# A change to a kernel

A Trainium2 kernel in Tile. Each change is traced through the code before it is run; then its result is given, and at the end why.

## The inputs

From the reference program:

~~~python
kernel_name = 'mk_adaln_attn_ffn_d2_seqx_r4_6bc801'
~~~

The reference program's inputs, by name, type and shape:

~~~text
x: float32 [2, 1024, 256]
itok_B_0_6: int32 [2]
itok_B_0_7: int32 [2]
itok_Sx32_0_1023: int32 [1024, 32]
condB_uprev: float32 [2]
itok_B_0_8: int32 [2]
mask_SxS_bk0: bool [1024, 1024]
mask_Sx32_bk1: bool [1024, 32]
L0_cond_down_w: float32 [8, 256, 128]
L0_cond_down_b: float32 [8, 128]
L0_cond_up_w: float32 [8, 128, 256]
L0_cond_up_b: float32 [8, 256]
L0_cond_ln_g: float32 [8, 256]
L0_cond_ln_b: float32 [8, 256]
L0_attn_key: float32 [4, 256, 256]
L0_attn_value: float32 [4, 256, 256]
L0_attn_time_maa_x: float32 [256]
L0_attn_time_maa_w: float32 [256]
L0_attn_time_maa_k: float32 [256]
L0_attn_time_maa_v: float32 [256]
L0_attn_time_maa_r: float32 [256]
L0_attn_time_maa_w1: float32 [256, 128]
L0_attn_time_maa_w2: float32 [4, 32, 256]
L0_attn_time_decay: float32 [256]
L0_attn_time_decay_w1: float32 [256, 64]
L0_attn_time_decay_w2: float32 [64, 256]
L0_attn_time_faaaa: float32 [4, 64]
L0_attn_W_r: float32 [256, 256]
L0_attn_W_k: float32 [256, 256]
L0_attn_W_v: float32 [256, 256]
L0_attn_W_o: float32 [256, 256]
L0_attn_ln_w: float32 [256]
L0_attn_ln_b: float32 [256]
L0_cond2_W1: float32 [256, 1024]
L0_cond2_b1: float32 [1024]
L0_cond2_W2: float32 [1024, 192]
L0_cond2_b2: float32 [192]
L0_cond2_We: float32 [8, 1024, 64]
L0_cond2_be: float32 [8, 64]
L0_ffn_Wg: float32 [256, 8]
L0_ffn_W1: float32 [8, 256, 1024]
L0_ffn_b1: float32 [8, 1024]
L0_ffn_W2: float32 [8, 1024, 256]
L0_ffn_b2: float32 [8, 256]
L1_cond_Wq: float32 [256, 256]
L1_cond_bq: float32 [256]
L1_cond_Wk: float32 [256, 256]
L1_cond_bk: float32 [256]
L1_cond_Wv: float32 [256, 256]
L1_cond_bv: float32 [256]
L1_cond_Wo: float32 [256, 256]
L1_cond_bo: float32 [256]
L1_attn_Wq: float32 [256, 16, 64]
L1_attn_Wk: float32 [256, 16, 64]
L1_attn_Wv: float32 [256, 16, 64]
L1_attn_Wo: float32 [16, 64, 256]
L1_cond2_W1: float32 [10, 256, 64]
L1_cond2_b1: float32 [10, 64]
L1_cond2_W2: float32 [10, 64, 256]
L1_cond2_b2: float32 [10, 256]
L1_cond2_gamma: float32 [10, 256]
L1_cond2_beta: float32 [10, 256]
L1_ffn_W_r: float32 [256, 256]
L1_ffn_W_k: float32 [256, 256]
L1_ffn_W_v: float32 [256, 256]
L1_ffn_mu_r: float32 [256]
L1_ffn_mu_k: float32 [256]
~~~

## The kernel

This version passes the check below. Parts that the changes do not touch are left out, as marked.

~~~python
from contextlib import ExitStack
import concourse.bass as bass
import concourse.tile as tile
from concourse import mybir
from concourse.ap import dram_disjoint_views
from concourse.masks import make_identity
from concourse._compat import with_exitstack
F32 = mybir.dt.float32
I32 = mybir.dt.int32
U8 = mybir.dt.uint8
AF = mybir.ActivationFunctionType
ALU = mybir.AluOpType
AX = mybir.AxisListType
PSUM = bass.MemoryType.PSUM
DRAM = bass.MemoryType.DRAM
P = 128
B = 2
S = 1024
T = B * S
C = 256
CK = 512
NCK = T // CK
NBLK = T // P
E = 8
CAP = 512
NSLOT = E * CAP
NEAR = 256
BIG = 1.0e30
VEC_W = dict(
    maa_x=2, maa_w=2, maa_k=2, maa_v=2, maa_r=2, td=2, u=2, lnw=2, lnb=2,
    c2b1=8, c2b2=2, mb1=64, bq=2, bk=2, odd=2, bv=2, bo=2, mur=2, muk=2,
)
VEC_AT = {}
_at = 0
for _n, _w in VEC_W.items():
    VEC_AT[_n] = (_at, _at + _w)
    _at += _w
NVEC = _at
def cols(widths):
    at, out = 0, {}
    for n, w in widths:
# ... lines 42 to 53 stand in the diff
    def vec(self, name, i=0, n=1):
        a, _ = VEC_AT[name]
        return self.vecs[:, a + i : a + i + n]
def staggered(items, *steps):
    for i in range(len(items) + len(steps) - 1):
        for j, step in enumerate(steps):
            if 0 <= i - j < len(items):
                step(items[i - j])
def part(t, table, name, c=None):
    a, b = table[name]
    v = t[:, a:b]
    return v if c is None else v.rearrange("p (c n) -> p c n", c=c)
def setup(k, ctx):
    nc, tc, ins = k.nc, k.tc, k.ins
# ... lines 68 to 79 stand in the diff
    nc.vector.memset(k.avg, 1.0 / C)
    k.avg64 = cp.tile([P, P], F32, name="avg64")
    nc.vector.memset(k.avg64, 0.0)
    for h in range(2):
        nc.vector.memset(k.avg64[64 * h : 64 * h + 64, 64 * h : 64 * h + 64], 1.0 / 64)
    k.ones = cp.tile([P, P], F32, name="ones")
    nc.vector.memset(k.ones, 1.0)
    k.eps = {}
# ... lines 88 to 97 stand in the diff
def load_cond2_0(k, pool):
    nc, ins = k.nc, k.ins
    k.c2w1 = pool.tile([P, 2, 1024], F32, name="c2w1")
    nc.sync.dma_start(out=k.c2w1, in_=ins["c2w1"])
    k.c2w2, k.c2b2 = [], []
    for b in range(B):
        i = nc.sync.value_load(ins["ids"][0:1, 2 + b : 3 + b], min_val=0, max_val=7)
        w = pool.tile([P, 8, C], F32, name=f"c2w2_{b}")
        nc.sync.dma_start(out=w[:, :, 0:192], in_=ins["c2w2"])
        nc.sync.dma_start(out=w[:, :, 192:256], in_=ins["c2we"][bass.ds(i, 1)].rearrange("o p k f -> p (o k) f"))
        v = pool.tile([P, 2], F32, name=f"c2b2_{b}")
        nc.vector.tensor_copy(v[:, 0:1], k.vec("c2b2", 0))
        nc.vector.tensor_copy(v[0:64, 1:2], k.vec("c2b2", 1)[0:64])
        nc.sync.dma_start(out=v[64:128, 1:2], in_=ins["c2be"][bass.ds(i, 1)].rearrange("o p f -> p (o f)"))
        k.c2w2.append(w)
        k.c2b2.append(v)
def load_late(k, pool):
    nc, ins = k.nc, k.ins
    k.wf = pool.tile([P, NWF], F32, name="wf")
    nc.sync.dma_start(out=k.wf, in_=ins["wf"])
    k.d2 = []
    for b in range(B):
        i = nc.sync.value_load(ins["ids"][0:1, 4 + b : 5 + b], min_val=0, max_val=9)
# ... lines 121 to 209 stand in the diff
        k.nc.vector.tensor_copy(q[:, :, 0:1], it["prev"]["q"][:, :, CK : CK + 1])
    else:
        k.nc.vector.memset(q[:, :, 0:1], 0.0)
    yield from adapter_steps(k, sp, pp, x, it["ch"], q[:, :, 1:], tables, names, hid)
def together(order, **steps):
    for i in order:
        if i in steps:
            next(steps[i])
def tmix_in(k, x, r, kk, w, v):
    nc, tc = k.nc, k.tc
    wa = k.wa
    w1 = part(wa, WA, "w1", 2)
    W = {n: part(wa, WA, n, 2) for n in "rkv"}
    dw1 = part(wa, WA, "dw1", 2)
    w2 = part(wa, WA, "w2")
    dw2 = part(wa, WA, "dw2")
    with (
        tiles(tc, name="mxs", bufs=1) as sp,
# ... lines 228 to 233 stand in the diff
            return adapted(k, sp, ap, x, it, (k.d0, D0), ("wd", "wu", "bd", "bu"), P)
        def mix(it):
            cur = it["q"][:, :, 1:]
            xx = sp.tile([P, 2, CK], F32, name="xx", bufs=2)
            nc.vector.tensor_sub(xx, it["q"][:, :, 0:CK], cur)
            xm = sp.tile([P, 2, CK], F32, name="xm")
            for c in range(2):
                nc.vector.scalar_tensor_tensor(
                    xm[:, c, :], xx[:, c, :], k.vec("maa_x", c), cur[:, c, :], ALU.mult, ALU.add
                )
            pm = ap.tile([P, CK], F32, name="pa")
            for c in range(2):
                nc.tensor.matmul(pm, lhsT=w1[:, c, :], rhs=xm[:, c, :], start=c == 0, stop=c == 1)
            m = sp.tile([P, CK], F32, name="m")
            nc.scalar.activation(m, pm, AF.Tanh)
            mixed = it["mixed"] = {n: sp.tile([P, 2, CK], F32, name=f"x{n}", bufs=2) for n in "wkvr"}
            yield
            for c in range(2):
                pf = [bank(f) for f in range(4)]
                for f in range(4):
                    fs = slice(f * 32, f * 32 + 32)
                    nc.tensor.matmul(pf[f], lhsT=w2[fs, c * P : (c + 1) * P], rhs=m[fs, :], start=True, stop=True)
                for f, n in enumerate("wkvr"):
                    t = mixed[n][:, c, :]
                    nc.vector.scalar_tensor_tensor(t, pf[f], k.vec(f"maa_{n}", c), xx[:, c, :], ALU.add, ALU.mult)
                    nc.gpsimd.tensor_add(t, t, cur[:, c, :])
                yield
        def project(it):
            b, l0 = it["ch"] // 2, (it["ch"] % 2) * CK
# ... lines 263 to 271 stand in the diff
                    pr = bank(at + c)
                    for i in range(2):
                        nc.tensor.matmul(
                            pr, lhsT=W[n][:, i, c * P : (c + 1) * P], rhs=mixed[n][:, i, :], start=i == 0, stop=i == 1
# ... lines 276 to 286 stand in the diff
                pv = bank(2 + j // 2, (P, 2, C))
                for jj in range(2):
                    for i in range(2):
                        nc.tensor.matmul(
                            pv[:, jj, :],
                            lhsT=mixed["v"][:, i, (j + jj) * P : (j + jj + 1) * P],
                            rhs=W["v"][:, i, :],
                            start=i == 0,
                            stop=i == 1,
                        )
                blk = (b * S + l0) // P + j
                nc.scalar.copy(v[:, blk : blk + 2, :], pv)
                yield
        its = [dict(ch=ch) for ch in range(NCK)]
        for i in range(NCK + 2):
            steps = {}
            for n, at, step in (("a", i, adapt), ("m", i - 1, mix), ("p", i - 2, project)):
# ... lines 304 to 310 stand in the diff
    M = NC - 1
    H = P // 2
    halves = [slice(i * H, i * H + H) for i in range(2)]
    with (
        tiles(tc, name="wka", bufs=1) as ap,
        tiles(tc, name="wks", bufs=2) as sp,
        tiles(tc, name="wkp", bufs=1, space=PSUM) as pp,
        tiles(tc, name="wkq", bufs=1, space=PSUM) as qp,
    ):
        eye = ap.tile([P, H], F32, name="eye")
        nc.vector.tensor_add(eye, k.ident[:, 0:H], k.ident[:, H:P])
        A = [ap.tile([P, 2, 2, NC, P], F32, name=f"A{b}") for b in range(B)]
        tot = [w[b].rearrange("p c t -> p (c t)") for b in range(B)]
        for b in range(B):
            nc.gpsimd.memset(A[b][halves[1], :, :, :, H:P].rearrange("p a c n t -> p (a c n) t"), 0.0)
        def scores(b, rr, take):
            ps = [pp.tile([P, 2, NC, H], F32, name=f"sc{par}") for par in range(2)]
            for c in range(2):
                for ck in range(NC):
                    for half in range(2):
                        ts = slice(ck * P + half * H, ck * P + (half + 1) * H)
                        for par in range(2):
                            nc.tensor.matmul(
                                ps[par][halves[half], c, ck, :],
                                lhsT=kk[b][halves[par], c, ts],
                                rhs=rr[halves[par], c, ts],
# ... lines 337 to 341 left out
        def decay(b, l):
# ... lines 343 to 345 left out
            kv = kk[b].rearrange("p c (n two h) -> p (c n) two h", two=2, h=h)
            rv = r[b].rearrange("p c (n two h) -> p (c n) two h", two=2, h=h)
            nc.gpsimd.tensor_mul(kv[:, :, 0, :], kv[:, :, 0, :], t2[:, :, 1].unsqueeze(2).to_broadcast([P, n, h]))
            nc.vector.tensor_mul(rv[:, :, 1, :], rv[:, :, 1, :], t2[:, :, 0].unsqueeze(2).to_broadcast([P, n, h]))
# ... lines 350 to 352 left out
        def last(b):
            ps = [pp.tile([P, 2, NC, H], F32, name=f"sc{par}") for par in range(2)]
            for c in range(2):
                for ck in range(NC):
                    for par in range(2):
                        nc.tensor.matmul(
                            ps[par][halves[0], c, ck, :],
                            lhsT=kk[b][halves[par], c, ck * P : ck * P + H],
# ... lines 361 to 370 left out
        def states(b):
            kt = sp.tile([P, NC, C], F32, name="ru")
            for n in range(0, M, 2):
                e = min(n + 2, M)
                pk = qp.tile([P, 2, C], F32, name="pk")
                for ck in range(n, e):
                    for c in range(2):
                        nc.tensor.transpose(
                            pk[:, ck - n, c * P : (c + 1) * P], kk[b][:, c, ck * P : (ck + 1) * P], k.ident
                        )
                nc.scalar.copy(kt[:, n:e, :], pk[:, 0 : e - n, :])
            td = sp.tile([P, 2, H, M], F32, name="td")
            nc.gpsimd.memset(td, 0.0)
            nc.vector.tensor_copy(
                td[:, :, :, 1:M],
                tot[b].rearrange("p (c n) -> p c n", c=2)[:, :, 1:M].unsqueeze(2).to_broadcast([P, 2, H, M - 1]),
            )
            pd = sp.tile([P, S], F32, name="tot0")[:, 0 : 2 * H * M].rearrange("p (c j n) -> p c j n", c=2, j=H)
            for c in range(2):
# ... lines 390 to 400 left out
                nc.scalar.copy(pd[:, c], pu[:, 0:M, :].rearrange("p n j -> p j n"))
            st = sp.tile([P, 2, H, M], F32, name="st")
            flat = [t.rearrange("p c j n -> p (c j n)") for t in (st, td, pd)]
            nc.vector.tensor_tensor_scan(flat[0], flat[1], flat[2], 0.0, ALU.mult, ALU.add)
            return st
        def output(b, st):
            for n in range(0, NC, 2):
                py = [qp.tile([P, 2, 2, 2, H], F32, name=f"py{half}") for half in range(2)]
                for c in range(2):
                    for i in range(2):
                        ck = n + i
                        for par in range(2):
                            o = c * P + par * H
                            for half, hs in enumerate(halves):
                                nc.tensor.matmul(
                                    py[half][halves[par], c, i].rearrange("p a t -> p (a t)"),
                                    lhsT=v[hs, b * NC + ck, o : o + H],
                                    rhs=A[b][hs, par, c, ck, :],
# ... lines 419 to 422 left out
                        for own in range(2 if ck else 0):
                            for half, hs in enumerate(halves):
                                at = half if own == 0 else 1 - half
                                nc.tensor.matmul(
                                    py[half][hs, c, i, own],
                                    lhsT=st[hs, c, :, ck - 1],
                                    rhs=r[b][hs, c, ck * P + at * H : ck * P + (at + 1) * H],
# ... lines 430 to 434 left out
                for a in range(2):
                    t = sp.tile([P, 2, 2, H], F32, name="half")
                    nc.scalar.copy(t, py[0][:, :, :, a])
                    nc.vector.tensor_add(yv[:, :, :, a], t, py[1][:, :, :, 1 - a])
        for b in range(B):
            ru = sp.tile([P, 2, S], F32, name="ru")
            for c in range(2):
                nc.scalar.activation(ru[:, c, :], r[b][:, c, :], AF.Copy, scale=k.vec("u", c))
            scores(b, ru, lambda d, ps: nc.vector.tensor_mul(d, ps, eye.unsqueeze(1).to_broadcast([P, 2 * NC, H])))
        for l in range(6):
            h = 1 << l
            for b in range(B):
                def take(d, ps):
                    dv, pv = (t.rearrange("p g (n two h) -> p g n two h", two=2, h=h)[:, :, :, 1, :] for t in (d, ps))
                    m = k.lvl[:, l].rearrange("p g (n h) -> p g n h", h=h)
                    nc.vector.copy_predicated(dv, m, pv)
                scores(b, r[b], take)
                decay(b, l)
        for b in range(B):
            last(b)
        for b in range(B):
            output(b, states(b))
def tmix_out(k, y, x):
    nc, tc = k.nc, k.tc
    wo = part(k.wa, WA, "o", 2)
    with tiles(tc, name="gos", bufs=2) as sp, tiles(tc, name="gop", bufs=2, space=PSUM) as pp:
        for ch in range(NCK):
            ts = slice(ch * CK, (ch + 1) * CK)
            yn = sp.tile([P, 2, CK], F32, name="yn")
            def emit(c, d, rr):
# ... lines 465 to 472 stand in the diff
                    nc.tensor.matmul(
                        po, lhsT=wo[:, i, c * P : (c + 1) * P], rhs=yn[:, i, :], start=i == 0, stop=i == 1
                    )
                nc.vector.tensor_add(x[:, c, ts], x[:, c, ts], po)
C2CK = [(0, 4), (4, 4), (8, 4), (12, 3), (15, 1)]
def cond2_0(k, x, o, choose, place):
    nc, tc = k.nc, k.tc
    with (
        tiles(tc, name="c2s", bufs=2) as sp,
        tiles(tc, name="c2p", bufs=3, space=PSUM) as pp,
        tiles(tc, name="c2q", bufs=2, space=PSUM) as qp,
    ):
        end = len(C2CK) - 1
        for ch, (b0, nb) in enumerate(C2CK):
            b = b0 * P // S
            n = nb * P
            ts = slice(b0 * P, b0 * P + n)
            h = sp.tile([P, 8, CK], F32, name="h")
            for m in range(8):
                ph = pp.tile([P, CK], F32, name="ph")
                for c in range(2):
                    nc.tensor.matmul(
                        ph[:, 0:n], lhsT=k.c2w1[:, c, m * P : (m + 1) * P], rhs=x[:, c, ts], start=c == 0, stop=c == 1
                    )
                nc.scalar.activation(h[:, m, 0:n], ph[:, 0:n], AF.Gelu, bias=k.vec("c2b1", m))
            if 0 < ch < end:
                place(ch - 1)
            for c in range(2):
# ... lines 501 to 509 left out
                nc.vector.tensor_scalar_add(o[:, c, ts], po[:, 0:n], k.c2b2[b][:, c : c + 1])
# ... lines 511 to 514 left out
def to_tokens(k, pp, src, blk, name):
    nc = k.nc
    pt = pp.tile([P, C], F32, name=name)
    for c in range(2):
        nc.tensor.transpose(pt[:, c * P : (c + 1) * P], src[:, c, blk * P : (blk + 1) * P], k.ident)
    return pt
class Route:
    def __init__(self, k, c2, xs, rp, rt, pp, qp):
        nc = k.nc
        self.k, self.c2, self.rp, self.rt, self.pp, self.qp = k, c2, rp, rt, pp, qp
        nb = CK // P
        self.rows = dram_disjoint_views(xs[:], 2 * NBLK)
        self.ct = rt.tile([P, NBLK, C], F32, name="ct")
        self.L = rt.tile([P, NBLK, E], F32, name="L")
        self.top = rt.tile([P, NBLK], F32, name="top")
        self.oh = [rt.tile([P, n, 2, E], F32, name=f"oh{ch}") for ch, (_, n) in enumerate(C2CK)]
        self.cum = rt.tile([P, NBLK, E], F32, name="cum")
        self.at = rt.tile([P, NBLK, 2], F32, name="at")
# ... lines 533 to 541 left out
        def iota(name, shape, pattern, base, channel):
            t = rt.tile(shape, F32, name=name)
# ... lines 544 to 548 left out
        self.base = [
            iota("base0", [P, nb, E], [[0, nb], [CAP, E]], -1, 0),
            iota("base1", [P, nb, E], [[0, nb], [CAP, E]], NSLOT + CAP, 0),
        ]
        self.own = iota("own", [P, NBLK, 2], [[-P, NBLK], [-T, 2]], -2 * NSLOT, -1)
        self.slot = iota("slot", [P, CAP // P], [[P, CAP // P]], 0, 1)
    def choose(self, ch):
        k = self.k
        nc = k.nc
        wg = part(k.wf, WF, "g", 2)
        b0, nb = C2CK[ch]
        N3 = [P, nb, E]
        bs = slice(b0, b0 + nb)
        pl = self.pp.tile([P, CK // P, E], F32, name="pl")[:, 0:nb]
        for j in range(nb):
            t0 = (b0 + j) * P
            for c in range(2):
                nc.tensor.matmul(
                    pl[:, j, :], lhsT=self.c2[:, c, t0 : t0 + P], rhs=wg[:, c, :], start=c == 0, stop=c == 1
# ... lines 568 to 572 left out
        for kk in range(2):
            if kk == 0:
# ... lines 575 to 577 left out
            nc.vector.reduce_max(mx, left, axis=AX.X)
            cand = self.rt.tile([P, CK // P, E], F32, name="cand", bufs=2)[:, 0:nb]
            nc.vector.tensor_tensor(cand, left, mx.unsqueeze(2).to_broadcast(N3), ALU.is_equal)
            nc.vector.scalar_tensor_tensor(cand, cand, -16.0, self.ie[:, 0:nb], ALU.mult, ALU.add)
            first = self.rt.tile([P, CK // P], F32, name="first", bufs=2)[:, 0:nb]
            nc.vector.tensor_reduce(first, cand, axis=AX.X, op=ALU.min)
            o = self.oh[ch][:, :, kk]
            nc.vector.tensor_tensor(o, cand, first.unsqueeze(2).to_broadcast(N3), ALU.is_equal)
            if kk == 0:
                left = self.rt.tile([P, CK // P, E], F32, name="left", bufs=2)[:, 0:nb]
                nc.vector.scalar_tensor_tensor(left, o, -BIG, L, ALU.mult, ALU.add)
    def place(self, ch):
        k = self.k
        nc = k.nc
        b0, nb = C2CK[ch]
        bs = slice(b0, b0 + nb)
# ... lines 594 to 598 left out
        for j, (j0, r) in enumerate(terms):
            n = nb - j0
            nc.tensor.matmul(
                cum[:, j0:], lhsT=k.ones, rhs=r.to_broadcast([P, n, 2, E]), start=False, stop=j == len(terms) - 1,
# ... lines 603 to 605 left out
        nc.vector.scalar_tensor_tensor(keep, cum, float(CAP), oh, ALU.is_le, ALU.mult)
# ... lines 607 to 610 left out
        at, kept = self.at[:, bs], self.kept[:, bs]
        nc.vector.reduce_sum(kept, keep, axis=AX.X)
        nc.vector.reduce_sum(at, slot, axis=AX.X)
# ... lines 614 to 616 left out
        for kk in range(2):
# ... lines 618 to 656 left out
        nc.vector.reduce_sum(den, ex, axis=AX.X)
# ... lines 658 to 663 left out
        for kk in range(2):
# ... lines 665 to 674 left out
        for ch, (b0, nb) in enumerate(C2CK):
# ... lines 676 to 680 left out
        for kk in range(2):
# ... lines 682 to 687 left out
def load_counts(k, pool):
    nc, ins = k.nc, k.ins
    k.idx = pool.tile([P, 8, 32], F32, name="idx")
    with tiles(k.tc, name="ldc", bufs=1) as lp:
# ... lines 692 to 714 left out
def load_expert(k, wp, e):
    nc, ins = k.nc, k.ins
    w1 = wp.tile([P, 2, 1024], F32, name="w1")
    nc.sync.dma_start(out=w1, in_=ins["mw1"][e])
    w2 = wp.tile([P, 8, C], F32, name="w2")
    nc.sync.dma_start(out=w2, in_=ins["mw2"][e])
    return w1, w2
def moe(k, xs, ys, wp, loaded):
    nc, tc, ins = k.nc, k.tc, k.ins
    with (
        tiles(tc, name="mos", bufs=2) as sp,
        tiles(tc, name="moc", bufs=1) as cp,
        tiles(tc, name="mop", bufs=2, space=PSUM) as pp,
    ):
        b2 = cp.tile([P, E * C], F32, name="b2")
        nc.sync.dma_start(out=b2, in_=ins["mb2"].to_broadcast([P, E * C]))
        for e in range(E):
            w1, w2 = loaded[e]
# ... lines 733 to 765 left out
def combine(k, x, ys):
    nc, tc = k.nc, k.tc
    with tiles(tc, name="mog", bufs=4) as gp, tiles(tc, name="moq", bufs=2, space=PSUM) as pp:
        for b4 in range(NCK):
# ... lines 770 to 788 left out
            for c in range(2):
                ts = slice(b4 * CK, (b4 + 1) * CK)
                nc.vector.tensor_add(x[:, c, ts], x[:, c, ts], po[c])
def load_cond1(k, pool):
    nc, ins = k.nc, k.ins
# ... lines 794 to 804 left out
    nc.scalar.activation(lam, u, AF.Exp, scale=-5.0)
    nc.vector.tensor_scalar_mul(lam, lam, 10.0)
    k.sel = pool.tile([P, B], F32, name="sel")
# ... lines 808 to 818 left out
    with tiles(k.tc, name="farp", bufs=1, space=PSUM) as pp:
# ... lines 820 to 822 left out
def cond1_project(k, x, b, pp, qT, kT, v, keys):
# ... lines 824 to 827 left out
    for t0 in range(0, S, CK):
# ... lines 829 to 851 left out
    for j in range(0, keys // P, 2):
        pv = pp.tile([P, 2, C], F32, name="pv")
        for jj in range(2):
            t0 = b * S + (j + jj) * P
# ... lines 856 to 863 left out
def cond1_divide(k, sp, tp, aU, aT, qs):
# ... lines 865 to 874 left out
    def back():
        pb = tp.tile([P, 4, P], F32, name="pa")
# ... lines 877 to 882 left out
def cond1_output(k, b, o, aT, pp, name):
    nc = k.nc
    wo = part(k.w1c, W1C, "o", 2)
    def step(half, c):
        ts = slice(b * S + half * CK, b * S + (half + 1) * CK)
# ... lines 888 to 893 left out
def cond1_near(k, x, o, ys):
    nc, tc = k.nc, k.tc
    nkb = NEAR // P
    with tiles(tc, name="l1r", bufs=2) as rp:
        its = []
        with tiles(tc, name="l1a", bufs=2, space=PSUM) as pp:
# ... lines 900 to 910 left out
        ):
# ... lines 912 to 925 left out
            def weights(it, half):
                b, q0, g = it["at"]
                for i in (2 * half, 2 * half + 1):
                    pe = sp.tile([P, 2, NEAR], F32, name="pe", bufs=10)
                    for j in range(2):
                        nm = sp.tile([P, 1], F32, name="nm", bufs=4)
# ... lines 932 to 999 left out
    with tiles(tc, name="l1r", bufs=1) as rp:
# ... lines 1001 to 1004 left out
        with tiles(tc, name="l1a", bufs=4, space=PSUM) as pp:
# ... lines 1006 to 1012 left out
        with tiles(tc, name="l1o", bufs=4, space=PSUM) as pp:
            for step in cond1_output(k, b, o, aT, pp, "po"):
                step()
def cond1_heads(k, b, qT, kT, v, aT, sp, pp, tp):
    nc, ins = k.nc, k.ins
    state = {}
    def scores(it):
# ... lines 1020 to 1025 left out
            t = state["bias", qb] = sp.tile([P, S], F32, name="bias")
# ... lines 1027 to 1042 left out
        for i in range(2):
            pe = sp.tile([P, S], F32, name="pe", bufs=4)
            nm = sp.tile([P, 1], F32, name="nm")
# ... lines 1046 to 1099 left out
def attn1(k, ci, x):
# ... lines 1101 to 1105 left out
    with tiles(tc, name="a1r", bufs=1) as rp, tiles(tc, name="a1s", bufs=2) as sp:
# ... lines 1107 to 1132 left out
        for b in range(B):
# ... lines 1134 to 1143 left out
            with tiles(tc, name="a1a", bufs=3, space=PSUM) as pp:
                for m in range(8):
                    ms = slice(m * P, (m + 1) * P)
                    for half in range(2):
                        ts = slice(b * S + half * CK, b * S + (half + 1) * CK)
# ... lines 1149 to 1158 left out
                for half in range(2):
                    hs = slice(half * CK, (half + 1) * CK)
                    for j in range(NB):
                        pv = pp.tile([P, CK], F32, name="pv")
                        t0 = b * S + j * P
                        for c in range(2):
                            nc.tensor.matmul(
                                pv, lhsT=ci[:, c, t0 : t0 + P], rhs=wv[:, c, hs], start=c == 0, stop=c == 1
# ... lines 1167 to 1171 left out
                    pv = pp.tile([P, CK], F32, name="pv")
                    for c in range(2):
                        nc.tensor.matmul(pv[0:G], lhsT=g[:, c, :], rhs=wv[:, c, hs], start=c == 0, stop=c == 1)
                    nc.vector.tensor_copy(sv[0:G, hs], pv[0:G])
# ... lines 1176 to 1180 left out
def attn1_heads(k, b, x, ci, kT, v, sk, sv, masks, rp, sp, pp, yp):
# ... lines 1182 to 1187 left out
    rows = {}
# ... lines 1189 to 1194 left out
    def queries(n):
# ... lines 1196 to 1208 left out
        rows["qT", n // 2] = qT
    def scores(it):
        n, m = it["at"]
# ... lines 1212 to 1216 left out
        hps = [slice(64 * i, 64 * i + 64) for i in range(2)]
        at = 0 if inner(n) else P
        pes4 = it["pe"] = [pes[(it["no"] * 4 + i) % 8] for i in range(4)]
        for pair in range(2):
            ps = pp.tile([P, 2, CK], F32, name="ps")
            den = sp.tile([P, 2], F32, name="den", bufs=4)
            qs = [rows["qT", n // 2][hp, m + pair, (n % 2) * P : (n % 2 + 1) * P] for hp in hps]
            for i, hp in enumerate(hps):
                keys = kT[hp, m + pair, k0 : k0 + 3 * P - at]
                nc.tensor.matmul(ps[:, i, at : 3 * P], lhsT=qs[i], rhs=keys, start=True, stop=True)
# ... lines 1227 to 1230 left out
            for i in range(2):
                nm = sp.tile([P, 1], F32, name="nm", bufs=6)
                pe = pes4[2 * pair + i][:, 0:W]
                nc.vector.tensor_tensor_reduce(
# ... lines 1235 to 1239 left out
                    op0=ALU.add,
                    op1=ALU.min,
                    accum_out=nm,
                )
                nc.scalar.activation(pe, pe, AF.Exp, bias=nm, scale=-1.0, accum_out=den[:, i : i + 1])
            rd = sp.tile([P, 2], F32, name="rd", bufs=3)
            nc.vector.reciprocal(rd, den)
# ... lines 1247 to 1249 left out
    def turn(it):
        n, m = it["at"]
        pt = [yp.tile([P, 4, P], F32, name=f"pt{j}") for j in range(3)]
        for h in range(4):
            for j in range(3):
                nc.tensor.transpose(pt[j][:, h, :], it["pe"][h][:, j * P : (j + 1) * P], k.ident)
        ptt = it["pt"] = sp.tile([P, 4, 4, P], F32, name="ptt")
        nc.scalar.copy(ptt[:, 0], pt[0])
        if inner(n):
            for i in range(2):
                nc.vector.tensor_mul(ptt[:, 1 + i], pt[1], tri[:, i : i + 1, :].to_broadcast([P, 4, P]))
# ... lines 1261 to 1263 left out
    def values(it):
        n, m = it["at"]
# ... lines 1266 to 1270 left out
        if m % 4 == 0:
            rows["py"] = yp.tile([P, 4, P], F32, name="py")
        py = rows["py"]
        for pair in range(2):
            for j, keys in blocks:
                for i in range(2):
                    hs = slice((2 * (m + pair) + i) * 64, (2 * (m + pair) + i) * 64 + 64)
                    nc.tensor.matmul(
                        py[64 * i : 64 * i + 64, (m + pair) % 4, :],
                        lhsT=keys[:, hs],
# ... lines 1281 to 1285 left out
        if m % 4 == 3:
            if n % 2 == 0 and m == 3:
                rows["yT"] = rp.tile([P, 8, 2 * P], F32, name="yT")
            ns = slice((n % 2) * P, (n % 2 + 1) * P)
            nc.scalar.copy(rows["yT"][:, m - 3 : m + 1, ns], py)
        if m == 7 and n % 2 == 1:
            output(n)
    def output(n):
        yT = rows["yT"]
        ts = slice(b * S + (n - 1) * P, b * S + (n + 1) * P)
# ... lines 1296 to 1301 left out
        nc.vector.tensor_add(x[:, :, ts], x[:, :, ts], po[:, :, 0 : 2 * P])
    items = [dict(at=(n, m)) for n in range(NB) for m in range(0, 8, 2)]
    for i, it in enumerate(items):
        it["no"] = i
    staggered(items, scores, turn, values)
def ffn1(k, x, out):
    nc, tc = k.nc, k.tc
    wr, wk, wv = (part(k.wf, WF, n, 2) for n in "rkv")
    with (
        tiles(tc, name="f1s", bufs=2) as sp,
# ... lines 1312 to 1317 stand in the diff
            ch = it["ch"]
            cur, prev = it["q"][:, :, 1:], it["q"][:, :, 0:CK]
            df = sp.tile([P, 2, CK], F32, name="df")
            nc.vector.tensor_sub(df, cur, prev)
            mix = {n: sp.tile([P, 2, CK], F32, name=f"x{n}") for n in "rk"}
            def mixed(n):
                for c in range(2):
                    nc.vector.scalar_tensor_tensor(
                        mix[n][:, c, :], df[:, c, :], k.vec(f"mu{n}", c), prev[:, c, :], ALU.mult, ALU.add
                    )
            def tokens(l, w, j0):
                t = pp.tile([P, 2, C], F32, name="f")
                for j in range(2):
                    js = slice((j0 + j) * P, (j0 + j + 1) * P)
# ... lines 1332 to 1334 left out
            mixed("k")
            ka = sp.tile([P, 2, CK], F32, name="ka")
            for c in range(2):
# ... lines 1338 to 1342 left out
                nc.scalar.activation(ka[:, c, :], pk, AF.Relu)
            nc.gpsimd.tensor_mul(ka, ka, ka)
            yield
            mixed("r")
            o = sp.tile([P, 4, C], F32, name="o")
            for j in range(0, 4, 2):
                nc.scalar.activation(o[:, j : j + 2, :], tokens(mix["r"], wr, j), AF.Sigmoid)
                yield
            for j in range(0, 4, 2):
                px = pp.tile([P, 2, C], F32, name="f")
                for jj in range(2):
                    t0 = (ch * 4 + j + jj) * P
                    for c in range(2):
                        nc.tensor.transpose(px[:, jj, c * P : (c + 1) * P], x[:, c, t0 : t0 + P], k.ident)
                yield
                oj = o[:, j : j + 2, :]
                nc.vector.tensor_mul(oj, oj, tokens(ka, wv, j))
                nc.vector.tensor_add(oj, oj, px)
                t0 = (ch * 4 + j) * P
                nc.sync.dma_start(out=out[t0 : t0 + 2 * P, :].rearrange("(j p) f -> p j f", p=P), in_=oj)
                yield
        its = [dict(ch=ch) for ch in range(NCK)]
        for i in range(NCK + 1):
            steps = {}
            for n, at, step in (("a", i, adapt), ("f", i - 1, ffn)):
# ... lines 1368 to 1374 stand in the diff
    k.nc, k.tc, k.ins = tc.nc, tc, ins
    nc = tc.nc
    dp = ctx.enter_context(tc.tile_pool(name="dram", bufs=1, space=DRAM))
    xs = dp.tile([2 * NSLOT + 2 * T, C], F32, name="xs")
    ys = dp.tile([NSLOT, C], F32, name="ys")
    xp = ctx.enter_context(tiles(tc, name="xres", bufs=1))
    x = xp.tile([P, 2, T], F32, name="x")
    xv = ins["xT"].rearrange("(c p) t -> p c t", p=P)
    setup(k, ctx)
    for ch in range(NCK):
        ts = slice(ch * CK, (ch + 1) * CK)
# ... lines 1386 to 1404 stand in the diff
                tmix_out(k, y, x)
    with tiles(tc, name="c", bufs=1) as cp:
        c2 = cp.tile([P, 2, T], F32, name="c2")
        with tiles(tc, name="cnt", bufs=1) as np_:
            load_counts(k, np_)
            load_cond1(k, np_)
            with tiles(tc, name="mor", bufs=1, side="right") as rp:
                with tiles(tc, name="mow", bufs=2, side="right") as ep:
                    with tiles(tc, name="mort", bufs=1, side="right") as rt:
                        with (
                            tiles(tc, name="w2", bufs=1) as wp,
                            tiles(tc, name="rtp", bufs=1, space=PSUM) as pp,
                        ):
                            load_cond2_0(k, wp)
                            loaded = [load_expert(k, ep, e) for e in range(2)]
                            route = Route(k, c2, xs, rp, rt, pp, pp)
                            cond2_0(k, x, c2, route.choose, route.place)
                            route.finish()
                    moe(k, xs, ys, ep, loaded)
                cond1_near(k, x, c2, ys)
            for b in range(B):
                far = nc.values_load(k.far[0:1, b : b + 1], min_val=0, max_val=2 * P)
                with tc.If(far > 0):
                    cond1_any(k, x, c2, b)
        with tiles(tc, name="w3", bufs=1) as wp:
            load_attn1(k, wp)
            attn1(k, c2, x)
    ffn1(k, x, out)
def layout(inputs):
    import numpy as np
    a = {n: np.asarray(v) for n, v in inputs.items()}
    f32 = np.float32
    def pm(w):
        c = w.shape[0] // P
# ... lines 1439 to 1446 stand in the diff
    odd = np.stack([(np.arange(P) // 16) % 2 == par for par in range(2)], 1).astype(f32)
    vecs = dict(
        maa_x=pv(a["L0_attn_time_maa_x"]), maa_w=pv(a["L0_attn_time_maa_w"]), maa_k=pv(a["L0_attn_time_maa_k"]),
        maa_v=pv(a["L0_attn_time_maa_v"]), maa_r=pv(a["L0_attn_time_maa_r"]), td=pv(a["L0_attn_time_decay"]),
        u=pv(a["L0_attn_time_faaaa"].reshape(-1)), lnw=pv(a["L0_attn_ln_w"]), lnb=pv(a["L0_attn_ln_b"]),
        c2b1=pv(a["L0_cond2_b1"]), c2b2=pv(np.concatenate([a["L0_cond2_b2"], np.zeros(64, f32)])),
        mb1=a["L0_ffn_b1"].reshape(64, P).T, bq=pv(a["L1_cond_bq"]), odd=odd,
        bk=pv(a["L1_cond_bk"]), bv=pv(quads(a["L1_cond_bv"])), bo=pv(a["L1_cond_bo"]), mur=pv(a["L1_ffn_mu_r"]), muk=pv(a["L1_ffn_mu_k"]),
# ... lines 1455 to 1462 stand in the diff
        o=pm(quads(a["L1_cond_Wo"].T)),
    )
    w1a = {n: pm(a[f"L1_attn_W{n}"].reshape(C, 1024)) for n in "qkv"}
    w1a["o"] = pm(a["L1_attn_Wo"].reshape(1024, C))
    wf = dict(r=pm(a["L1_ffn_W_r"].T), k=pm(a["L1_ffn_W_k"].T), v=pm(a["L1_ffn_W_v"].T), g=pm(a["L0_ffn_Wg"]))
    d0 = [
        dict(
            wd=pm(a["L0_cond_down_w"][i]), wu=a["L0_cond_up_w"][i], bd=pv(a["L0_cond_down_b"][i]),
            bu=pv(a["L0_cond_up_b"][i]), g=pv(a["L0_cond_ln_g"][i]), b=pv(a["L0_cond_ln_b"][i]),
        )
        for i in range(8)
# ... lines 1474 to 1480 stand in the diff
    ]
    def pack(parts, table):
        return np.concatenate([parts[n] for n in table], -1)
    s = np.arange(P)[:, None] % 64
    lvl = []
    for h in 1 << np.arange(6):
        t = np.arange(64).reshape(-1, 2, h)[:, 1].reshape(1, -1)
        lvl.append(((s // h) % 2 == 0) & (t // h == s // h + 1))
    lvl = np.stack(lvl, 1)
    out = dict(
        xT=a["x"].reshape(T, C).T,
        ids=np.concatenate([a["itok_B_0_6"], a["itok_B_0_7"], a["itok_B_0_8"]])[None, :],
        vecs=pack(vecs, VEC_AT), wa=pack(wa, WA), w1c=pack(w1c, W1C), w1a=pack(w1a, W1A), wf=pack(wf, WF),
        d0=np.stack([pack(d, D0) for d in d0]), d2=np.stack([pack(d, D2) for d in d2]),
        lvl=lvl,
        c2w1=pm(a["L0_cond2_W1"]).reshape(P, 2, 1024), c2w2=pm(a["L0_cond2_W2"]).reshape(P, 8, 192),
        c2we=np.stack([pm(w) for w in a["L0_cond2_We"]]).reshape(8, P, 8, 64), c2be=a["L0_cond2_be"][:, :, None],
        mw1=np.stack([pm(w) for w in a["L0_ffn_W1"]]).reshape(E, P, 2, 1024),
        mw2=np.stack([pm(w) for w in a["L0_ffn_W2"]]).reshape(E, P, 8, C),
        mb2=a["L0_ffn_b2"].reshape(1, E * C),
# ... lines 1501 to 1503 left out
    return {n: np.ascontiguousarray(v) for n, v in out.items()}
def kernel(**inputs):
    import concourse.bacc as bacc
    from concourse.bass_utils import run_bass_kernel_spmd
    nc = bacc.Bacc("TRN2", target_bir_lowering=False, num_devices=1)
    arrays = {f"in_{n}": v for n, v in layout(inputs).items()}
    ins = {
        n[3:]: nc.dram_tensor(n, v.shape, mybir.dt.from_np(v.dtype), kind="ExternalInput").ap()
        for n, v in arrays.items()
    }
    out = nc.dram_tensor("out_x", (T, C), F32, kind="ExternalOutput").ap()
    with tile.TileContext(nc) as tc:
        program(tc, ins, out)
    r = run_bass_kernel_spmd(nc, [arrays], core_ids=[0])
    return r.results[0]["out_x"].reshape(B, S, C)
~~~

## The check

Each version is built for the chip and then run in the instruction-level simulator with its race detector on. The run must end, and the outputs must be finite and agree with the reference within bounds. A version can fail by a data race, a semaphore race, a deadlock, NaN or inf, wrong values, a read of memory that it has not written, or a refusal by the build. The simulator fills memory that was never written with NaN and refuses most reads of bytes that still belong to an earlier tile. Tile gives a tile its slot at its first write; tiles of one tag take their slots in the order in which the code first writes them, while other ready work may be reordered; a deadlock over slots is found when the kernel is built.

## Change 1, to the kernel above

~~~diff
--- before.py
+++ after.py
@@ -42,12 +42,12 @@
         out[n] = (at, at + w)
         at += w
     return out, at
-WA, NWA = cols([("w1", 256), ("r", 512), ("k", 512), ("v", 512), ("o", 512), ("dw1", 128), ("w2", 256), ("dw2", 256)])
+WA, NWA = cols([("w1", 256), ("r", 512), ("k", 512), ("v", 512), ("o", 512), ("dw1", 256), ("w2", 256), ("dw2", 256)])
 W1C, NW1C = cols([("q", 512), ("k", 512), ("v", 512), ("o", 512)])
 W1A, NW1A = cols([("q", 2048), ("k", 2048), ("v", 2048), ("o", 2048)])
 WF, NWF = cols([("r", 512), ("k", 512), ("v", 512), ("g", 16)])
 D0, ND0 = cols([("wd", 256), ("wu", 256), ("bd", 1), ("bu", 2), ("g", 2), ("b", 2)])
-D2, ND2 = cols([("w1", 128), ("w2", 256), ("b1", 1), ("b2", 2), ("g", 2), ("b", 2)])
+D2, ND2 = cols([("w1", 256), ("w2", 256), ("b1", 1), ("b2", 2), ("g", 2), ("b", 2)])
 def tiles(tc, **how):
     return tc.tile_pool(reuse_waits="tile", **how)
 class Ctx:
@@ -68,12 +68,6 @@
     cp = ctx.enter_context(tiles(tc, name="const", bufs=1))
     k.vecs = cp.tile([P, NVEC], F32, name="vecs")
     nc.sync.dma_start(out=k.vecs, in_=ins["vecs"])
-    k.d0 = []
-    for b in range(B):
-        i = nc.sync.value_load(ins["ids"][0:1, b : b + 1], min_val=0, max_val=7)
-        t = cp.tile([P, ND0], F32, name=f"d0_{b}")
-        nc.sync.dma_start(out=t, in_=ins["d0"][bass.ds(i, 1)].rearrange("o p f -> p (o f)"))
-        k.d0.append(t)
     k.ident = cp.tile([P, P], F32, name="ident")
     make_identity(nc, k.ident)
     k.avg = cp.tile([P, P], F32, name="avg")
@@ -88,10 +82,18 @@
     for n, e in (("ln", 1e-5), ("gn", 0.00064)):
         k.eps[n] = cp.tile([P, 1], F32, name=f"eps_{n}")
         nc.vector.memset(k.eps[n], e)
-def load_attn0(k, pool):
+def load_adapter0(k, pool):
+    nc, ins = k.nc, k.ins
+    k.d0 = []
+    for b in range(B):
+        i = nc.sync.value_load(ins["ids"][0:1, b : b + 1], min_val=0, max_val=7)
+        t = pool.tile([P, ND0], F32, name=f"d0_{b}")
+        nc.sync.dma_start(out=t, in_=ins["d0"][bass.ds(i, 1)].rearrange("o p f -> p (o f)"))
+        k.d0.append(t)
+def load_attn0(k, pool, raw):
     k.wa = pool.tile([P, NWA], F32, name="wa")
     k.nc.sync.dma_start(out=k.wa, in_=k.ins["wa"])
-    lvl = pool.tile([P, 6, P // 4], U8, name="lvl")
+    lvl = raw.tile([P, 6, P // 4], U8, name="lvl")
     k.nc.sync.dma_start(out=lvl, in_=k.ins["lvl"])
     k.lvl = pool.tile([P, 6, 2 * S // P, P // 4], U8, name="lvls")
     k.nc.gpsimd.tensor_copy(k.lvl, lvl.unsqueeze(2).to_broadcast([P, 6, 2 * S // P, P // 4]))
@@ -121,89 +123,102 @@
         t = pool.tile([P, ND2], F32, name=f"d2_{b}")
         nc.sync.dma_start(out=t, in_=ins["d2"][bass.ds(i, 1)].rearrange("o p f -> p (o f)"))
         k.d2.append(t)
-def norm_steps(k, sp, pp, y, groups, eps, emit, tags, bufs, nd="nd"):
+def norm_chunk(k, sp, pp, y, emit):
     nc = k.nc
-    one = groups == 1
-    avg = k.avg if one else k.avg64
-    d = sp.tile([P, 2, CK], F32, name=nd) if nd else y
-    if one:
-        pm = pp.tile([P, CK], F32, name=tags[0], bufs=bufs)
-        for c in range(2):
-            nc.tensor.matmul(pm, lhsT=avg, rhs=y[:, c, :], start=c == 0, stop=c == 1)
-        for c in range(2):
-            nc.vector.tensor_sub(d[:, c, :], y[:, c, :], pm)
-    else:
-        for c in range(2):
-            pm = pp.tile([P, CK], F32, name=tags[0], bufs=bufs)
-            nc.tensor.matmul(pm, lhsT=avg, rhs=y[:, c, :], start=True, stop=True)
-            nc.vector.tensor_sub(d[:, c, :], y[:, c, :], pm)
+    d = sp.tile([P, 2, CK], F32, name="nd")
+    for c in range(2):
+        pm = pp.tile([P, CK], F32, name="nm")
+        nc.tensor.matmul(pm, lhsT=k.avg64, rhs=y[:, c, :], start=True, stop=True)
+        nc.vector.tensor_sub(d[:, c, :], y[:, c, :], pm)
     sq = sp.tile([P, 2, CK], F32, name="nsq")
     nc.scalar.activation(sq, d, AF.Square)
-    yield
     nb = CK // P
-    if one:
-        pv = pp.tile([P, nb], F32, name=tags[1])
+    pv = pp.tile([P, nb * 4], F32, name="nv")
+    sel = k.avg64.rearrange("p (g j) -> p g j", g=2)[:, :, 0]
+    for j in range(nb):
+        for c in range(2):
+            at = (j * 2 + c) * 2
+            nc.tensor.matmul(pv[:, at : at + 2], lhsT=sq[:, c, j * P : (j + 1) * P], rhs=sel, start=True, stop=True)
+    std = sp.tile([P, nb * 4], F32, name="nstd")
+    nc.scalar.activation(std, pv, AF.Sqrt, bias=k.eps["gn"])
+    rs = sp.tile([P, nb * 4], F32, name="nrs")
+    nc.vector.reciprocal(rs, std)
+    for c in range(2):
+        pb = pp.tile([P, CK], F32, name="nb")
         for j in range(nb):
-            for c in range(2):
-                nc.tensor.matmul(
-                    pv[:, j : j + 1], lhsT=sq[:, c, j * P : (j + 1) * P], rhs=avg[:, 0:1], start=c == 0, stop=c == 1
-                )
-        n = nb
-    else:
-        pv = pp.tile([P, nb * 4], F32, name=tags[1])
-        sel = avg.rearrange("p (g j) -> p g j", g=2)[:, :, 0]
-        for j in range(nb):
-            for c in range(2):
-                at = (j * 2 + c) * 2
-                nc.tensor.matmul(
-                    pv[:, at : at + 2], lhsT=sq[:, c, j * P : (j + 1) * P], rhs=sel, start=True, stop=True
-                )
-        n = nb * 4
-    std = sp.tile([P, n], F32, name="nstd")
-    nc.scalar.activation(std, pv, AF.Sqrt, bias=eps)
-    rs = sp.tile([P, n], F32, name="nrs")
-    nc.vector.reciprocal(rs, std)
-    yield
-    pb = None
-    for c in range(2):
-        if pb is None or not one:
-            pb = pp.tile([P, CK], F32, name=tags[2], bufs=bufs)
-            for j in range(nb):
-                if one:
-                    l = rs[:, j : j + 1].to_broadcast([P, P])
-                else:
-                    l = sp.tile([P, P], F32, name="nl")
-                    at = (j * 2 + c) * 2
-                    nc.vector.tensor_copy(
-                        l.rearrange("p (g j) -> p g j", g=2), rs[:, at : at + 2].unsqueeze(2).to_broadcast([P, 2, 64])
-                    )
-                nc.tensor.matmul(pb[:, j * P : (j + 1) * P], lhsT=l, rhs=k.ident, start=True, stop=True)
+            l = sp.tile([P, P], F32, name="nl")
+            at = (j * 2 + c) * 2
+            nc.vector.tensor_copy(
+                l.rearrange("p (g j) -> p g j", g=2), rs[:, at : at + 2].unsqueeze(2).to_broadcast([P, 2, 64])
+            )
+            nc.tensor.matmul(pb[:, j * P : (j + 1) * P], lhsT=l, rhs=k.ident, start=True, stop=True)
         emit(c, d[:, c, :], pb)
-    yield
+def centre_weights(k, sp, pp, packed, table, n_wu, n_bu):
+    nc = k.nc
+    for t in packed:
+        wu, bu = (part(t, table, n) for n in (n_wu, n_bu))
+        m = sp.tile([P, 2], F32, name="cwm")
+        nc.vector.reduce_sum(m[:, 0:1], wu, axis=AX.X)
+        nc.vector.tensor_scalar_mul(m[:, 0:1], m[:, 0:1], 1.0 / C)
+        nc.vector.tensor_scalar(wu, wu, m[:, 0:1], None, ALU.subtract)
+        pb = pp.tile([P, CK], F32, name="nv")
+        for c in range(2):
+            nc.tensor.matmul(pb[:, 0:1], lhsT=k.avg, rhs=bu[:, c : c + 1], start=c == 0, stop=c == 1)
+        nc.vector.tensor_copy(m[:, 1:2], pb[:, 0:1])
+        nc.vector.tensor_scalar(bu, bu, m[:, 1:2], None, ALU.subtract)
 def adapter_steps(k, sp, pp, x, ch, dst, tables, names, hid):
     nc = k.nc
     packed, table = tables
     n_wd, n_wu, n_bd, n_bu = names
     b, t0 = ch // 2, ch * CK
+    ts = slice(t0, t0 + CK)
+    nb = CK // P
     wd = part(packed[b], table, n_wd, 2)
     wu, bd, bu, g, bb = (part(packed[b], table, n) for n in (n_wu, n_bd, n_bu, "g", "b"))
+    both = sp.tile([P, CK], F32, name="both")
+    nc.gpsimd.tensor_add(both, x[:, 0, ts], x[:, 1, ts])
     pz = pp.tile([P, CK], F32, name="ad", bufs=2)
     for c in range(2):
-        nc.tensor.matmul(pz[0:hid], lhsT=wd[:, c, :], rhs=x[:, c, t0 : t0 + CK], start=c == 0, stop=c == 1)
+        nc.tensor.matmul(pz, lhsT=wd[:, c, :], rhs=x[:, c, ts], start=c == 0, stop=c == 1)
     z = sp.tile([P, CK], F32, name="z")
-    nc.scalar.activation(z[0:hid], pz[0:hid], AF.Relu, bias=bd[0:hid])
-    yield
+    nc.scalar.activation(z, pz, AF.Relu, bias=bd)
+    pm = pp.tile([P, CK], F32, name="ad", bufs=2)
+    nc.tensor.matmul(pm, lhsT=k.avg, rhs=both, start=True, stop=True)
     y = sp.tile([P, 2, CK], F32, name="y")
     for c in range(2):
-        py = pp.tile([P, CK], F32, name="ad", bufs=2)
-        nc.tensor.matmul(py, lhsT=wu[0:hid, c * P : (c + 1) * P], rhs=z[0:hid], start=True, stop=True)
-        nc.vector.scalar_tensor_tensor(y[:, c, :], py, bu[:, c : c + 1], x[:, c, t0 : t0 + CK], ALU.add, ALU.add)
+        nc.vector.tensor_sub(y[:, c, :], x[:, c, ts], pm)
     yield
-    def emit(c, d, r):
+    py = [pp.tile([P, CK], F32, name="ad", bufs=2) for c in range(2)]
+    for c in range(2):
+        hs = slice(0, hid) if hid == P else slice(c * hid, (c + 1) * hid)
+        nc.tensor.matmul(py[c], lhsT=wu[hs, c * P : (c + 1) * P], rhs=z[hs], start=True, stop=True)
+    for c in range(2):
+        nc.vector.scalar_tensor_tensor(y[:, c, :], py[c], bu[:, c : c + 1], y[:, c, :], ALU.add, ALU.add)
+    sq = sp.tile([P, 2, CK], F32, name="nsq")
+    nc.scalar.activation(sq, y, AF.Square)
+    both = sp.tile([P, CK], F32, name="both")
+    nc.gpsimd.tensor_add(both, sq[:, 0, :], sq[:, 1, :])
+    yield
+    pv = pp.tile([P, nb], F32, name="nv")
+    for j in range(nb):
+        nc.tensor.matmul(
+            pv[:, j : j + 1], lhsT=both[:, j * P : (j + 1) * P], rhs=k.avg[:, 0:1], start=True, stop=True
+        )
+    std = sp.tile([P, nb], F32, name="nstd")
+    nc.scalar.activation(std, pv, AF.Sqrt, bias=k.eps["ln"])
+    rs = sp.tile([P, nb], F32, name="nrs")
+    nc.vector.reciprocal(rs, std)
+    yield
+    pb = pp.tile([P, CK], F32, name="ad", bufs=2)
+    for j in range(nb):
+        nc.tensor.matmul(
+            pb[:, j * P : (j + 1) * P], lhsT=rs[:, j : j + 1].to_broadcast([P, P]), rhs=k.ident, start=True, stop=True
+        )
+    for c in range(2):
         t = sp.tile([P, CK], F32, name="t")
-        nc.vector.scalar_tensor_tensor(t, d, g[:, c : c + 1], r, ALU.mult, ALU.mult)
+        nc.vector.scalar_tensor_tensor(t, y[:, c, :], g[:, c : c + 1], pb, ALU.mult, ALU.mult)
         nc.scalar.activation(dst[:, c, :], t, AF.Identity, bias=bb[:, c : c + 1])
-    yield from norm_steps(k, sp, pp, y, 1, k.eps["ln"], emit, ("ad", "nv", "ad"), 2, nd=None)
+    yield
 def adapted(k, sp, pp, x, it, tables, names, hid):
     q = it["q"] = sp.tile([P, 2, CK + 1], F32, name="q", bufs=2)
     if it["ch"] % 2:
@@ -228,6 +243,7 @@
         tiles(tc, name="adp", bufs=1, space=PSUM) as ap,
         tiles(tc, name="mxp", bufs=1, space=PSUM) as pp,
     ):
+        centre_weights(k, sp, ap, k.d0, D0, "wu", "bu")
         def bank(i, shape=(P, CK)):
             return pp.tile(list(shape), F32, name=f"f{i}")
         def adapt(it):
@@ -263,9 +279,9 @@
             mixed = it["mixed"]
             pd = bank(0)
             for c in range(2):
-                nc.tensor.matmul(pd[0:64], lhsT=dw1[:, c, :], rhs=mixed["w"][:, c, :], start=c == 0, stop=c == 1)
+                nc.tensor.matmul(pd, lhsT=dw1[:, c, :], rhs=mixed["w"][:, c, :], start=c == 0, stop=c == 1)
             dd = sp.tile([P, CK], F32, name="dd")
-            nc.scalar.activation(dd[0:64], pd[0:64], AF.Tanh)
+            nc.scalar.activation(dd, pd, AF.Tanh)
             yield
             for n, dst, at, copy in (("k", kk, 1, nc.scalar.copy), ("r", r, 0, nc.vector.tensor_copy)):
                 for c in range(2):
@@ -276,11 +292,13 @@
                         )
                     copy(dst[b][:, c, l0 : l0 + CK], pr)
                     yield
-            for c in range(2):
-                pw = bank(c)
-                nc.tensor.matmul(pw, lhsT=dw2[0:64, c * P : (c + 1) * P], rhs=dd[0:64], start=True, stop=True)
+            pw = [bank(c) for c in range(2)]
+            for c in range(2):
+                hs = slice(64 * c, 64 * c + 64)
+                nc.tensor.matmul(pw[c], lhsT=dw2[hs, c * P : (c + 1) * P], rhs=dd[hs], start=True, stop=True)
+            for c in range(2):
                 e = sp.tile([P, CK], F32, name="ew", bufs=2)
-                nc.scalar.activation(e, pw, AF.Exp, bias=k.vec("td", c))
+                nc.scalar.activation(e, pw[c], AF.Exp, bias=k.vec("td", c))
                 nc.scalar.activation(w[b][:, c, l0 : l0 + CK], e, AF.Exp, scale=-1.0)
             yield
             for j in range(0, CK // P, 2):
@@ -304,7 +322,7 @@
                 if 0 <= at < NCK:
                     its[at]["prev"] = its[at - 1]
                     steps[n] = step(its[at])
-            together("apmpapamppaamppp", **steps)
+            together("apmpapmppaamppp", **steps)
 def wkv(k, r, kk, w, v, y):
     nc, tc = k.nc, k.tc
     NC = S // P
@@ -465,8 +483,7 @@
                 t = sp.tile([P, CK], F32, name="t")
                 nc.vector.scalar_tensor_tensor(t, d, k.vec("lnw", c), rr, ALU.mult, ALU.mult)
                 nc.scalar.activation(yn[:, c, :], t, AF.Identity, bias=k.vec("lnb", c))
-            for _ in norm_steps(k, sp, pp, y[:, :, ts], 2, k.eps["gn"], emit, ("nm", "nv", "nb"), 2):
-                pass
+            norm_chunk(k, sp, pp, y[:, :, ts], emit)
             for c in range(2):
                 po = pp.tile([P, CK], F32, name="pw")
                 for i in range(2):
@@ -1312,6 +1329,7 @@
         tiles(tc, name="adp", bufs=1, space=PSUM) as ap,
         tiles(tc, name="f1p", bufs=5, space=PSUM) as pp,
     ):
+        centre_weights(k, sp, ap, k.d2, D2, "w2", "b2")
         def adapt(it):
             return adapted(k, sp, ap, x, it, (k.d2, D2), ("w1", "w2", "b1", "b2"), 64)
         def ffn(it):
@@ -1368,7 +1386,7 @@
                 if 0 <= at < NCK:
                     its[at]["prev"] = its[at - 1]
                     steps[n] = step(its[at])
-            together("afafaffafaff", **steps)
+            together("afaffafaff", **steps)
 @with_exitstack
 def program(ctx: ExitStack, tc: tile.TileContext, ins, out):
     k = Ctx()
@@ -1386,19 +1404,21 @@
         nc.scalar.dma_start(out=x[:, :, ts], in_=xv[:, :, ts])
     lp = ctx.enter_context(tiles(tc, name="late", bufs=1))
     with tiles(tc, name="w0", bufs=1) as wp:
-        load_attn0(k, wp)
+        load_adapter0(k, wp)
         with tiles(tc, name="rkwv", bufs=1) as ap:
             r, kk, w = ([ap.tile([P, 2, S], F32, name=f"{n}{b}") for b in range(B)] for n in "rkw")
             v = ap.tile([P, NBLK, C], F32, name="v")
-            load_late(k, lp)
-            z = wp.tile([P, C], F32, name="z")
-            nc.vector.memset(z, 0.0)
-            for i in range(2 * NSLOT // 1024):
-                nc.sync.dma_start(
-                    out=xs[i * 1024 : (i + 1) * 1024, :].rearrange("(p j) f -> p j f", p=P),
-                    in_=z.unsqueeze(1).to_broadcast([P, 8, C]),
-                )
-            tmix_in(k, x, r, kk, w, v)
+            with tiles(tc, name="zero", bufs=1) as zp:
+                load_attn0(k, wp, zp)
+                load_late(k, lp)
+                z = zp.tile([P, C], F32, name="z")
+                nc.vector.memset(z, 0.0)
+                for i in range(2 * NSLOT // 1024):
+                    nc.sync.dma_start(
+                        out=xs[i * 1024 : (i + 1) * 1024, :].rearrange("(p j) f -> p j f", p=P),
+                        in_=z.unsqueeze(1).to_broadcast([P, 8, C]),
+                    )
+                tmix_in(k, x, r, kk, w, v)
             with tiles(tc, name="y0", bufs=1) as yp:
                 y = yp.tile([P, 2, T], F32, name="y")
                 wkv(k, r, kk, w, v, y)
@@ -1439,8 +1459,8 @@
         return w.reshape(c, P, -1).transpose(1, 0, 2).reshape(P, -1)
     def pv(v):
         return v.reshape(-1, P).T
-    def rows(w):
-        return np.concatenate([w, np.zeros((P - w.shape[0], *w.shape[1:]), w.dtype)])
+    def twice(w, axis):
+        return np.concatenate([w, w], axis)
     def quads(w):
         w = w.reshape(2, 4, 2, 16, *w.shape[1:])
         return w.swapaxes(1, 2).reshape(256, *w.shape[4:])
@@ -1455,8 +1475,8 @@
     )
     wa = dict(
         w1=pm(a["L0_attn_time_maa_w1"]), r=pm(a["L0_attn_W_r"]), k=pm(a["L0_attn_W_k"]), v=pm(a["L0_attn_W_v"]),
-        o=pm(a["L0_attn_W_o"]), dw1=pm(a["L0_attn_time_decay_w1"]),
-        w2=a["L0_attn_time_maa_w2"].reshape(P, C), dw2=rows(a["L0_attn_time_decay_w2"]),
+        o=pm(a["L0_attn_W_o"]), dw1=pm(twice(a["L0_attn_time_decay_w1"], 1)),
+        w2=a["L0_attn_time_maa_w2"].reshape(P, C), dw2=twice(a["L0_attn_time_decay_w2"], 0),
     )
     w1c = dict(
         q=pm(a["L1_cond_Wq"].T), k=pm(a["L1_cond_Wk"].T), v=pm(quads(a["L1_cond_Wv"]).T),
@@ -1474,7 +1494,8 @@
     ]
     d2 = [
         dict(
-            w1=pm(a["L1_cond2_W1"][i]), w2=rows(a["L1_cond2_W2"][i]), b1=rows(a["L1_cond2_b1"][i][:, None]),
+            w1=pm(twice(a["L1_cond2_W1"][i], 1)), w2=twice(a["L1_cond2_W2"][i], 0),
+            b1=twice(a["L1_cond2_b1"][i][:, None], 0),
             b2=pv(a["L1_cond2_b2"][i]), g=pv(a["L1_cond2_gamma"][i]), b=pv(a["L1_cond2_beta"][i]),
         )
         for i in range(10)
~~~

### Trace

**1. The hunks in order.**
- `WA` and `D2`: `dw1` and `w1` go from 128 to 256 columns.
- `setup`: the `d0` loads move to `load_adapter0(k, pool)`. `load_attn0` gains `raw` for the U8 `lvl` tile.
- `norm_steps` becomes `norm_chunk` (tags `nd`, `nm`, `nsq`, `nv`, `nstd`, `nrs`, `nl`, `nb`).
- New `centre_weights` uses SBUF tag `cwm` and PSUM tag `nv`, and rewrites `wu` and `bu` in place.
- `adapter_steps` is rewritten with a new tag `both`, and `ad` is used for `pz`, `pm`, `py` and `pb`.
- `tmix_in`: `centre_weights` call, 128-row `pd`/`dd`, and `pw` split over row halves. The order string becomes `"apmpapmppaamppp"`.
- `tmix_out`: calls `norm_chunk`.
- `ffn1`: `centre_weights` call. The order string becomes `"afaffafaff"`.
- `program`: pool `zero` holds `lvl` and `z`.
- `layout`: `twice` replaces `rows`.

**2. Do the packed shapes match the tables?** `pm(twice(a["L0_attn_time_decay_w1"], 1))` turns 256×64 into 256×128, then P×256, which agrees with `("dw1", 256)`. `dw2` turns 64×256 into 128×256, matching its 256 columns on 128 partitions. For `d2`, `w1` is P×256, `w2` is 128×256 and `b1` is 128×1, so the width is 256+256+1+2+2+2 = 519, and `ND2` follows. `rows` has no remaining use in the printed hunks. The shapes agree.

**3. Is the centred algebra the old layer norm?** The old form took y = x + wuᵀz + bu and subtracted the mean over 256 channels. The new one subtracts each row's mean from `wu` (`reduce_sum`, then `1.0 / C`). It subtracts the mean of `bu` by a matmul with `k.avg`, filled with `1.0 / C`, over c = 0, 1, and the mean of x by `pm`, from `both` = x0 + x1. The sum is the same centred y. The variance takes `both` = sq0 + sq1 against `k.avg[:, 0:1]`, one `start=True` matmul per column j = 0..3. That is the mean square. The algebra holds.

**4. Are the halves for `hid` = 64 right?** With c = 1, `hs` is 64..127. `z` there is a copy of rows 0..63, since `w1` and `b1` are doubled, and `wu[64:128, 128:256]` is the doubled `w2`. `centre_weights` treats each row alone, so both copies are centred alike. For `hid == P` the slice is the whole array.

**5. Can two row tiles meet in one PSUM bank?** The Trainium skill's PSUM page says that different row tiles must not write one bank at the same time. `py[0]` and `py[1]` are two live tiles of tag `ad` with `bufs=2`, hence two banks. `pw[0]` and `pw[1]` are tags `f0` and `f1`. The earlier full-height users `pz` and `pm` are each read before the slot is reused: `py[0]` needs `pz` released after the Relu, and `py[1]` needs `pm` released after the second `tensor_sub`. Both reads come earlier in the code. `pb` takes the slot of `py[0]` after its `scalar_tensor_tensor`. There is no collision and no cycle over slots.

**6. PSUM banks.** In `tmix_in`: `ad` 2, `nv` 1, `pa` 1, f0..f3 4, which makes 8. The `pb` in `centre_weights`, tagged `nv`, is [P, 512] fp32, exactly one bank. In `ffn1`: 3 + 5 = 8. It fits.

**7. SBUF in `tmix_in`.** Constants are about 2.5 KiB, x 16, `late` 10.1 and `w0` 19.1. `rkwv` is 64, `zero` about 1.2 and `mxs` about 74 with `both`. The sum is near 187 KiB, under the roughly 208 KiB that the skill's SBUF page gives as usable.

**8. Single-buffer tags.** `both` is written, read by the `pm` matmul, then written again for the squares. `y` lives from the first `a` step to the fourth, and the next chunk's first write follows in program order. `cwm` is read by `tensor_scalar` before the second trip. The `gpsimd` additions take SBUF operands only, which the engine allows. `k.lvl` stays in `wp`, so closing `zero` before `wkv` removes only the raw `lvl`, whose reader is the earlier `tensor_copy`.

**9. Does the `tmix_in` order string still drain its generators?** `adapter_steps` has 4 yields: after centred x, after the squares, after the reciprocal, and after the emission. `mix` has 1 + 2 = 3. `project` has 1 after `dd`, 4 in the k/r loop, 1 after `pw` and 2 in the v loop, making 8. `"apmpapmppaamppp"` holds a = 4, m = 3 and p = 8. Each generator reaches its last yield, and every write precedes it.

**10. Does the `ffn1` order string do the same?** `together` calls `next(steps[i])` once per letter, and nothing else drains a generator. For `adapt`, `"afaffafaff"` has a at places 1, 3, 6 and 8, so 4 against 4 yields.

For `ffn` the yields are: 1 after `nc.gpsimd.tensor_mul(ka, ka, ka)`, 2 in the Sigmoid loop, and 2 per trip of the last loop over j = 0, 2. That is 7. The old `"afafaffafaff"` has f at places 2, 4, 6, 7, 9, 11 and 12, which is 7. The new string has f at 2, 4, 5, 7, 9 and 10, which is 6.

**11. What is lost?** For chunk 0: f1 computes `ka`, f2 the Sigmoid for j = 0, f3 the Sigmoid for j = 2. f4 makes the transposes for j = 0, f5 its products and its `dma_start`, and f6 the transposes for j = 2, stopping at the yield. The seventh call would run `nc.vector.tensor_mul(oj, oj, tokens(ka, wv, j))`, the addition of `px`, and `nc.sync.dma_start(out=out[t0 : t0 + 2 * P, :]...)` with t0 = (0·4 + 2)·128 = 256.

It never happens. At i = 2 `steps` holds a fresh generator for chunk 1, and the old one is dropped. The same holds in the middle trip (chunk 2: rows 1280..1535) and the last (chunk 3: rows 1792..2047). Lines 1332–1334 and 1338–1342 are left out, but a further yield there could only leave more undone.

**12. How does it show?** Half of `out_x`, rows 256..511 of every 512, has no writer. `out` is written nowhere else in the printed code. No wait depends on the missing DMA, and the `px` tile left unread is only a written PSUM tile, so neither a hang nor a race follows. Memory never written is filled with NaN, so the output is not finite there.

**13. Weighing.** The missing seventh `f` step is certain on every schedule, and the other places closed. The forecast is NaN in the returned output. Wrong finite values would be the alternative if the output buffer began as zeros, and a refused read of unwritten memory is less likely, since no instruction reads those rows.

Verdict before the run: it produces NaN or inf (chance of passing: 3 in 100).

### Result

The version produced NaN or inf.

~~~text
output 0 (2, 1024, 256): relative error nan (under 2e-2 is asked for); farthest at (0, 256, 0): nan for 1.914447546005249; 262144 of 524288 elements are not finite
~~~

## Trying a fix

Steps 10 to 12 found this. The message's 262144 elements are 4 chunks × 256 rows × 256 columns, and (0, 256, 0) is the first row of chunk 0's missing store. The repair must supply the seventh `f` while keeping `adapt` at four calls.

~~~diff
--- before.py
+++ after.py
@@ -1387,5 +1387,5 @@
                     its[at]["prev"] = its[at - 1]
                     steps[n] = step(its[at])
-            together("afaffafaff", **steps)
+            together("afafffafaff", **steps)
 @with_exitstack
 def program(ctx: ExitStack, tc: tile.TileContext, ins, out):
~~~

The new string has `a` at 1, 3, 7, 9 and `f` at 2, 4, 5, 6, 8, 10, 11: four and seven, matching both generators. It is the old passing order with one `a` removed, so `f` tiles keep their order, and no pool grows. The count of 262144 leaves no second missing step. The remaining risk is a wrong value hidden by the NaN, since the centred algebra has not yet been compared over all rows. Chance of passing: 93 in 100.

The patched version passed the check.

The run confirms that seven `f` calls suffice and that outputs agree over all rows; the patched version was not run on a chip. The patch cures the fault and gives up nothing of the change. The forecast's "The count of 262144 leaves no second missing step" is false: an eighth yield before the last loop would leave the same rows unwritten. The pass is what rules it out.

## Why change 1 failed

A Python generator runs only as far as its last `next`; here `together` makes one per letter, and nothing drains `ffn` afterwards. Code behind the last yield reached emits no instruction. The seven letters f in the old string protected the last store. The rule comes from the printed code, and the NaN fill from the check's description.

A chip would be harmed as well (not run): the program holds no instruction that writes those rows, so they would return whatever the buffer held.

The trace in hindsight. The forecast was right, and step 10 decided it; steps 11 and 12 carried it to the output. Step 8 errs in one place: closing `zero` removes not only the raw `lvl` but also `z`, whose readers are the earlier `dma_start` calls into `xs`; it does no harm.

Step 11 argued about left-out lines in `ffn` that a further yield there could only leave more undone. The patched version, which passes with seven letters f, shows that there is none that costs a store. The alternative of finite values in step 13 is settled by the message. The patched version differs from the failing one in this string alone and passes, so the check found no fault in the centred weights, the row halves or the `ad` slots; that pass settles nothing about the chip.

To carry over. Where a string of letters steps generators and nothing drains them afterwards, recount every letter against every generator's yields when the string or a generator's yields are edited, and look at what follows the last yield that is reached.
